# Both layer-norm applications moved from the Vector engine to the Scalar engine, with a per-row shift computed on GpSimd

A Trainium2 kernel in raw Bass, reviewed for correctness before it was run.

## The reference

~~~python
import numpy as np
import jax
import jax.numpy as jnp
def _softmax(x, axis=-1):
    return jax.nn.softmax(x, axis=axis)
def _gelu(x):
    return jax.nn.gelu(x, approximate=True)
def _silu(x):
    return jax.nn.silu(x)
def _sigmoid(x):
    return jax.nn.sigmoid(x)
def _layernorm(x, axis=-1, eps=1e-05):
    m = jnp.mean(x, axis=axis, keepdims=True)
    v = jnp.var(x, axis=axis, keepdims=True)
    return (x - m) / jnp.sqrt(v + eps)
def _scatter_add(tgt, idx, src, axis=0):
    return tgt.at[idx].add(src)
def _segment_sum(src, seg, n):
    return jax.ops.segment_sum(src, seg, n)
kernel_name = 'mk_seq_preln_d1_jaxref_r8_ceba30'
def setup_inputs(seed: int=0):
    np.random.seed(seed)
    _w = jnp.asarray
    def _L0_attn_setup():
        import jax, jax.numpy as jnp
        import numpy as np
        H = 16
        EPS_DEN = 1e-06
        def _decay_scan(x, decay, init):
            xT = jnp.moveaxis(x, 2, 0)
            def step(s, xt):
                s = decay * s + xt
                return (s, s)
            _, ys = jax.lax.scan(step, init, xT)
            return jnp.moveaxis(ys, 0, 2)
        def _phi(z):
            return jax.nn.elu(z) + 1.0
        def _reference_tuple_inner(x, w_qkv, w_out, decay_param):
            B, T, Hid = x.shape
            D = Hid // H
            qkv = x @ w_qkv
            q, k, v = jnp.split(qkv, 3, axis=-1)
            def to_bhtd(t):
                return t.reshape(B, T, H, D).transpose(0, 2, 1, 3)
            q = _phi(to_bhtd(q))
            k = _phi(to_bhtd(k))
            v = to_bhtd(v)
            decay = jax.nn.sigmoid(decay_param).reshape(1, H, 1)
            init = jnp.zeros((B, H, D), dtype=x.dtype)
            running_kv = _decay_scan(k * v, decay, init)
            running_ksum = _decay_scan(k, decay, init)
            den = jnp.clip(jnp.sum(q * running_ksum, axis=-1, keepdims=True), EPS_DEN, None)
            out = q * running_kv / den
            out = out.transpose(0, 2, 1, 3).reshape(B, T, Hid) @ w_out
            new_kv = running_kv[:, :, -1, :]
            new_ksum = running_ksum[:, :, -1, :]
            return (out, new_kv, new_ksum)
        key = jax.random.key(seed)
        k1, k2, k3 = jax.random.split(key, 3)
        x = jax.random.normal(k1, (2, 512, 256), dtype=jnp.float32)
        w_qkv = jax.random.normal(k2, (256, 768), dtype=jnp.float32) * 0.02
        w_out = jax.random.normal(k3, (256, 256), dtype=jnp.float32) * 0.02
        decay_param = jnp.full((H,), 0.95, dtype=jnp.float32)
        return {'x': x, 'w_qkv': w_qkv, 'w_out': w_out, 'decay_param': decay_param}
    _L0_attn_in = _L0_attn_setup()
    def _L0_ffn_setup():
        import jax, jax.numpy as jnp
        import numpy as np
        B, S, H = (1, 64, 256)
        I = 192
        E = 32
        K = 4
        SCALE = 1.8
        key = jax.random.key(seed)
        ks = jax.random.split(key, 9)
        init = lambda k, shape: jax.random.normal(k, shape, jnp.float32) * (1.0 / np.sqrt(shape[-1]))
        return {'x': jax.random.normal(ks[0], (B, S, H), jnp.float32), 'router_w': init(ks[1], (E, H)), 'router_b': jnp.zeros((E,), jnp.float32), 'gate_w': init(ks[2], (E, I, H)), 'up_w': init(ks[3], (E, I, H)), 'down_w': init(ks[4], (E, H, I)), 'shared_gate_w': init(ks[5], (I, H)), 'shared_up_w': init(ks[6], (I, H)), 'shared_down_w': init(ks[7], (H, I))}
    _L0_ffn_in = _L0_ffn_setup()
    _d = {'L0_attn_x': _L0_attn_in['x'], 'L0_attn_w_qkv': _L0_attn_in['w_qkv'], 'L0_attn_w_out': _L0_attn_in['w_out'], 'L0_attn_decay_param': _L0_attn_in['decay_param'], 'L0_ffn_router_w': _L0_ffn_in['router_w'], 'L0_ffn_router_b': _L0_ffn_in['router_b'], 'L0_ffn_gate_w': _L0_ffn_in['gate_w'], 'L0_ffn_up_w': _L0_ffn_in['up_w'], 'L0_ffn_down_w': _L0_ffn_in['down_w'], 'L0_ffn_shared_gate_w': _L0_ffn_in['shared_gate_w'], 'L0_ffn_shared_up_w': _L0_ffn_in['shared_up_w'], 'L0_ffn_shared_down_w': _L0_ffn_in['shared_down_w']}
    _x0 = _d['L0_attn_x']
    _d['L0_attn_x'] = jax.random.normal(jax.random.fold_in(jax.random.key(seed), 1), (8, 512, 256), dtype=_x0.dtype)
    del _x0
    return _d
def reference(L0_attn_x, L0_attn_w_qkv, L0_attn_w_out, L0_attn_decay_param, L0_ffn_router_w, L0_ffn_router_b, L0_ffn_gate_w, L0_ffn_up_w, L0_ffn_down_w, L0_ffn_shared_gate_w, L0_ffn_shared_up_w, L0_ffn_shared_down_w):
    def _L0_attn_ref(x, w_qkv, w_out, decay_param):
        import jax, jax.numpy as jnp
        import numpy as np
        H = 16
        EPS_DEN = 1e-06
        def _decay_scan(x, decay, init):
            xT = jnp.moveaxis(x, 2, 0)
            def step(s, xt):
                s = decay * s + xt
                return (s, s)
            _, ys = jax.lax.scan(step, init, xT)
            return jnp.moveaxis(ys, 0, 2)
        def _phi(z):
            return jax.nn.elu(z) + 1.0
        def _reference_tuple_inner(x, w_qkv, w_out, decay_param):
            B, T, Hid = x.shape
            D = Hid // H
            qkv = x @ w_qkv
            q, k, v = jnp.split(qkv, 3, axis=-1)
            def to_bhtd(t):
                return t.reshape(B, T, H, D).transpose(0, 2, 1, 3)
            q = _phi(to_bhtd(q))
            k = _phi(to_bhtd(k))
            v = to_bhtd(v)
            decay = jax.nn.sigmoid(decay_param).reshape(1, H, 1)
            init = jnp.zeros((B, H, D), dtype=x.dtype)
            running_kv = _decay_scan(k * v, decay, init)
            running_ksum = _decay_scan(k, decay, init)
            den = jnp.clip(jnp.sum(q * running_ksum, axis=-1, keepdims=True), EPS_DEN, None)
            out = q * running_kv / den
            out = out.transpose(0, 2, 1, 3).reshape(B, T, Hid) @ w_out
            new_kv = running_kv[:, :, -1, :]
            new_ksum = running_ksum[:, :, -1, :]
            return (out, new_kv, new_ksum)
        return _reference_tuple_inner(x, w_qkv, w_out, decay_param)[0]
    def _L0_ffn_ref(x, router_w, router_b, gate_w, up_w, down_w, shared_gate_w, shared_up_w, shared_down_w):
        import jax, jax.numpy as jnp
        import numpy as np
        B, S, H = (1, 64, 256)
        I = 192
        E = 32
        K = 4
        SCALE = 1.8
        b, s, h = x.shape
        xf = x.reshape(-1, h).astype(jnp.float32)
        logits = xf @ router_w.T + router_b
        top_vals, top_idx = jax.lax.top_k(logits, K)
        rw = jax.nn.softmax(top_vals, axis=-1) * SCALE
        combine = jnp.einsum('tke,tk->te', jax.nn.one_hot(top_idx, E, dtype=xf.dtype), rw)
        g = jax.nn.silu(jnp.einsum('th,eih->tei', xf, gate_w))
        u = jnp.einsum('th,eih->tei', xf, up_w)
        routed = jnp.einsum('tei,ehi,te->th', g * u, down_w, combine)
        sg = jax.nn.silu(xf @ shared_gate_w.T)
        su = xf @ shared_up_w.T
        shared = sg * su @ shared_down_w.T
        return (routed + shared).reshape(b, s, h)
    x = L0_attn_x
    x = x + _L0_attn_ref(_layernorm(x, axis=-1), L0_attn_w_qkv, L0_attn_w_out, L0_attn_decay_param)
    x = x + _L0_ffn_ref(_layernorm(x, axis=-1), L0_ffn_router_w, L0_ffn_router_b, L0_ffn_gate_w, L0_ffn_up_w, L0_ffn_down_w, L0_ffn_shared_gate_w, L0_ffn_shared_up_w, L0_ffn_shared_down_w)
    return x
_drawn_inputs = setup_inputs
def setup_inputs(seed=0):
    import zlib
    import numpy as np
    out = dict(_drawn_inputs(seed))
    spreads = {'L0_attn_decay_param': (0.949999988079071, 0.6), 'L0_ffn_router_b': (0.0, 0.1)}
    factors = {'L0_attn_w_qkv': 3.524, 'L0_attn_w_out': 3.43}
    for name, (base, spread) in spreads.items():
        noise = np.random.default_rng([zlib.crc32(name.encode()), seed]).standard_normal(out[name].shape)
        drawn = base * np.exp(spread * noise) if base else spread * noise
        out[name] = jnp.asarray(drawn.astype(out[name].dtype))
    for name, factor in factors.items():
        out[name] = (out[name] * factor).astype(out[name].dtype)
    return out
~~~

## The kernel before

This version passed the check below.

Parts that the change does not touch are left out, as marked.

~~~python
import concourse.bass as bass
from concourse import mybir
from contextlib import ExitStack
def moe_block(nc, x, w_qkv, w_out, decay_param, router_w, router_b, gate_w, up_w, down_w,
              shared_gate_w, shared_up_w, shared_down_w, w_late, out):
    f32, f16, i32, u32 = mybir.dt.float32, mybir.dt.float16, mybir.dt.int32, mybir.dt.uint32
    ALU = mybir.AluOpType
    ACT = mybir.ActivationFunctionType
    AX = mybir.AxisListType
    P = 128
    NB, S, H = x.shape
    T = NB * S
    NT = T // P
    TS = S // P
    HC = H // P
    HEADS = decay_param.shape[0]
    D = H // HEADS
    E, I, _ = gate_w.shape
    K = 4
    LN_EPS = 1e-5
    DEN_EPS = 1e-6
    IC = I - P
    GU = 2 * I
    GUW = HC * 2 * GU
    DNW = 4 * H
    EW = GUW + DNW
    NE = E + 1
    PREP = 3
    EARLY = PREP * NB
    ROUTED = T * K // P + E
    TILES = NT + ROUTED
    ROUND = 4
    DEEP = 16
    XG = 7
    BATCH = 8
    CAP = T + P
    ROW = 2 * H + 32
    ID_AT, SHARE_AT, EXP_AT = 2 * H, 2 * H + 8, 2 * H + 16
    SCALE = 1.8
    xv = x.rearrange("b (j p) h -> b p j h", p=P)
    ctx = ExitStack()
    with ctx:
        def sb(name, shape, dt):
            return ctx.enter_context(nc.sbuf_tensor(name, shape, dt))
        def ps(name, shape, dt=f32):
            return ctx.enter_context(nc.psum_tensor(name, shape, dt))
        def sem(name):
            return ctx.enter_context(nc.semaphore(name))
        ACCS = 3
        xrow = nc.dram_tensor("xrow_scratch", [T, ROW // 2], f32, kind="Internal").ap()
        xlist = nc.dram_tensor("xlist_scratch", [E * CAP + P, ROW // 2], f32, kind="Internal").ap()
        acc = [nc.dram_tensor(f"acc{n}_scratch", [T + P, H], f32, kind="Internal").ap() for n in range(ACCS)]
# ... lines 53 to 58 left out
        W = sb("W", [P, NE * EW], f16)
        LATE = (NE - EARLY) * EW // 2
        late = W[:, EARLY * EW:NE * EW].bitcast(f32)
        ARENA = 8448
# ... lines 63 to 75 left out
        kv = [carve(S) for _ in range(HC)]
        kphi = [carve(S) for _ in range(HC)]
        qks = [carve(S) for _ in range(HC)]
        qphi = [carve(S) for _ in range(HC)]
        ksum = [carve(S) for _ in range(HC)]
        kvsum = [carve(S) for _ in range(HC)]
        attn_words = carve(HC * S)
        attnT = attn_words.rearrange("p (c t) -> p c t", c=HC)
        rden_rows = attn_words.rearrange("p (j h) -> p j h", j=TS)
        xn = carve(TS * H).rearrange("p (j h) -> p j h", j=TS)
        blockones_at = carve(P)
        rden = carve(TS * HEADS)
        carve = carver(arena, ARENA)
        gu_nat = carve(PREP * 3 * H).rearrange("p (e m h) -> p e m h", e=PREP, m=3)
        dn_nat = carve(PREP * HC * (I + IC)).rearrange("p (e c i) -> p e c i", e=PREP, c=HC)
        row_words = carve(TS * H).rearrange("p (j h) -> p j h", j=TS)
        rows = row_words.bitcast(f16)
        x_sb = [carve(TS * H).rearrange("p (j h) -> p j h", j=TS) for _ in range(2)]
        x1_sb = carve(TS * H).rearrange("p (j h) -> p j h", j=TS)
        xn2 = x1_sb
        xT2 = [carve(H).bitcast(f16).rearrange("p (s c t) -> p s c t", s=2, c=HC) for _ in range(2)]
        LW = GUW // 2 + DNW // 2
        carve = carver(arena, ARENA)
        STAGES = 2
        stage = [carve(LW) for _ in range(STAGES)]
# ... lines 101 to 108 left out
        STAGED = PREP * (3 * H + HC * (I + IC))
# ... lines 110 to 148 left out
        LISTS = 4
# ... lines 150 to 180 left out
        wstage_loaded = sem("wstage_loaded")
        x1_stored = sem("x1_stored")
        xrow_stored = sem("xrow_stored")
        setup_pool = sem("setup_pool")
        consts_made = sem("consts_made")
        setup_mm = sem("setup_mm")
        setup_act = sem("setup_act")
        setup_dve = sem("setup_dve")
        ln_stats = [sem(f"ln_stats{n}") for n in range(2)]
        ln_aggr = [sem(f"ln_aggr{n}") for n in range(2)]
        ln_vare = [sem(f"ln_vare{n}") for n in range(2)]
        ln_rstd = [sem(f"ln_rstd{n}") for n in range(2)]
        xn_ready = sem("xn_ready")
        xn_transposed = sem("xn_transposed")
        xnT_ready = sem("xnT_ready")
        k_ready, q_ready, v_ready = sem("k_ready"), sem("q_ready"), sem("v_ready")
        k_acted, q_acted = sem("k_acted"), sem("q_acted")
        kphi_done, kv_done, ksum_done = sem("kphi_done"), sem("kv_done"), sem("ksum_done")
        qphi_done, kvsum_done = sem("qphi_done"), sem("kvsum_done")
        qks_done, qkv_done = sem("qks_done"), sem("qkv_done")
        den_ready = sem("den_ready")
        den_clipped, den_inverted = sem("den_clipped"), sem("den_inverted")
        rden_spread, rden_turned = sem("rden_spread"), sem("rden_turned")
        attn_done = sem("attn_done")
        proj_ready = sem("proj_ready")
# ... lines 206 to 251 left out
        IN_WINDOW = tiles_listed(NB)[-1] + 1
# ... lines 253 to 266 left out
        SLOTS = [("prep", n) for n in range(3)] + [("xn", c) for c in range(HC)] + [("prep", n) for n in range(3, 6)] \
            + [("xn2", j) for j in range(TS)] + [("prep", n) for n in range(6, 9)]
        assert len(SLOTS) == 15
        ORDER = [("rank", 0)] + SLOTS
# ... lines 271 to 284 left out
        def wait_bank(eng, kind, n, st):
# ... lines 286 to 291 left out
            if bank_at(kind, n) < HC:
                eng.wait_ge(*evacuated("xn", bank_at(kind, n), -1))
        def load_experts(eng, b):
            q0 = 0
            if b == 0:
                q0 = 1
                for src, dst in ((shared_gate_w[0:P], gu_nat[:, 0, 0]), (shared_gate_w[P:I], gu_nat[0:IC, 0, 1]),
                                 (shared_up_w[0:P - IC], gu_nat[IC:P, 0, 1]), (shared_up_w[P - IC:I], gu_nat[:, 0, 2]),
                                 (shared_down_w.rearrange("(c p) i -> p c i", p=P), dn_nat[:, 0, :, 0:I]),
                                 (shared_down_w[:, P:I].rearrange("(c p) i -> p c i", p=P), dn_nat[:, 0, :, I:I + IC])):
                    eng.dma_start(dst, src).then_inc(wstage_loaded, 16)
            e = PREP * b - 1 + q0
            which = slice(e, e + PREP - q0)
            for src, dst in ((gate_w[which, 0:P], gu_nat[:, q0:PREP, 0]), (gate_w[which, P:I], gu_nat[0:IC, q0:PREP, 1]),
                             (up_w[which, 0:P - IC], gu_nat[IC:P, q0:PREP, 1]), (up_w[which, P - IC:I], gu_nat[:, q0:PREP, 2])):
                eng.dma_start(dst, src.rearrange("e p h -> p e h")).then_inc(wstage_loaded, 16)
            for q in range(q0, PREP):
                down = down_w[e + q - q0]
# ... lines 310 to 313 left out
        LATE_N = NE - EARLY
        def late_tile(t):
            return (t - 5) // 3 if 5 <= t < 5 + 3 * LATE_N and (t - 5) % 3 == 0 else None
        WS = 256.0
        @block.sync
        def _(sp):
# ... lines 320 to 358 left out
            FIRST = XG
# ... lines 360 to 365 left out
            def step(st):
# ... lines 367 to 372 left out
                if b == NB:
                    sp.wait_ge(xn_ready, TS * NB)
                    for t in range(FIRST):
                        load_tile(t)
                if st.past:
                    store_payload(b - 2)
                if st.before:
                    sp.wait_ge(x1_done, 2 * b)
                    sp.dma_start(x1_v[b - 1], x1_sb).then_inc(x1_stored, 16)
                    sp.wait_ge(split_done, 2 * b)
                    sp.dma_start(xrow_v[b - 1][:, :, 0:H], row_words).then_inc(xrow_stored, 16)
                if st.now:
                    if not st.before:
                        sp.wait_ge(setup_mm, 1)
                    sp.dma_start(x1_sb, xv[b]).then_inc(residual_loaded, 16)
                if b >= 3:
                    for j in tiles_listed(b)[3:]:
# ... lines 390 to 399 left out
            AHEAD = XG - 1
# ... lines 401 to 445 left out
        def _(pool):
            nc.gpsimd.memset(ident32[:, :], 0.0).then_inc(setup_pool, 1)
            nc.gpsimd.memset(row_words, 0.0).then_inc(zeros_made, 1)
            nc.gpsimd.memset(headsel, 0.0).then_inc(setup_pool, 1)
            nc.gpsimd.memset(ones_row, 1.0).then_inc(consts_made, 1)
            nc.gpsimd.memset(mhalf[:, :], -0.5).then_inc(consts_made, 1)
            nc.gpsimd.memset(eps[:, :], LN_EPS).then_inc(consts_made, 1)
            pool.wait_ge(setup_pool, 2)
            nc.gpsimd.affine_select(out=ident32[:, :], in_=ident32[:, :], compare_op=ALU.not_equal, fill=1.0,
                                    base=0, pattern=[[-1, P]], channel_multiplier=1).then_inc(consts_made, 1)
            hv = headsel.rearrange("p (h d) -> p h d", d=D)
            nc.gpsimd.affine_select(out=hv, in_=hv, compare_op=ALU.not_equal, fill=1.0,
                                    base=0, pattern=[[-1, HEADS], [0, D]], channel_multiplier=1).then_inc(consts_made, 1)
            pool.wait_ge(consts_made, 5)
            nc.gpsimd.tensor_copy(ident16[:, :], ident32[:, :]).then_inc(consts_made, 1)
            nc.gpsimd.iota(iota_i, [[1, E]], base=0, channel_multiplier=0).then_inc(setup_pool, 1)
            nc.gpsimd.iota(tiles_i[:, 0:2], [[P, 2]], base=0, channel_multiplier=1).then_inc(setup_pool, 1)
            nc.gpsimd.memset(before[:, :], 1.0).then_inc(setup_pool, 1)
            nc.gpsimd.memset(payload, 0.0).then_inc(route_made, 1)
            nc.gpsimd.memset(one16[:, :], 1.0).then_inc(route_made, 1)
            nc.gpsimd.memset(one[:, :], 1.0).then_inc(route_made, 1)
            nc.gpsimd.memset(seen[0][:, :], 0.0).then_inc(route_made, 1)
            pool.wait_ge(setup_pool, 5)
            nc.gpsimd.tensor_copy(iota_e[:, :], iota_i).then_inc(route_made, 1)
            nc.gpsimd.tensor_copy(row[:, :], tiles_i[:, 0:2]).then_inc(route_made, 1)
            nc.gpsimd.affine_select(out=before[:, :], in_=before[:, :], compare_op=ALU.is_ge, fill=0.0,
                                    base=-1, pattern=[[1, P]], channel_multiplier=-1).then_inc(route_made, 1)
            def k_sum_product(b, c):
                pool.wait_ge(qphi_done, HC * b + c + 1)
                pool.wait_ge(ksum_done, HC * b + c + 1)
                nc.gpsimd.tensor_tensor(qks[c], qphi[c], ksum[c], ALU.mult).then_inc(qks_done, 1)
            def kv_sum_product(b, c):
                pool.wait_ge(kvsum_done, HC * b + c + 1)
                nc.gpsimd.tensor_tensor(kvsum[c], qphi[c], kvsum[c], ALU.mult).then_inc(qkv_done, 1)
            def root(n, b):
                pool.wait_ge(ln_aggr[n], TS * b + TS)
                nc.gpsimd.tensor_tensor(vare[n][:, :], mv[n][:, :, 1], eps[:, :], ALU.add).then_inc(ln_vare[n], 1)
                pool.wait_ge(ln_vare[n], b + 1)
                nc.gpsimd.tensor_tensor(rstd[n][:, :], vare[n][:, :], mhalf[:, :], ALU.pow).then_inc(ln_rstd[n], 1)
            def list_rows(j, which=range(K)):
                for k in which:
                    if k == 0:
                        pool.wait_ge(list_loaded[j % LISTS], 16 * (j // LISTS + 1))
                        pool.wait_ge(dest_done, j // TS + 1)
                    n = K * j + k
                    nc.gpsimd.indirect_dma_start(xlist[:, :], bass.IndirectOffsetOnAxis(ap=dest[:, n:n + 1], axis=0),
                                                 list_row[j % LISTS][:, :], None).then_inc(rows_listed[j % LISTS], 16)
            def number_rows(b):
                if b >= 1:
                    pool.wait_ge(pay_stored, 16 * b)
                nc.gpsimd.iota(ids, [[P, TS], [0, 1]], base=P * TS * b, channel_multiplier=1).then_inc(ids_made, 1)
            def step(st):
                b = st.b
                if b == NB:
                    pool.wait_ge(prep_transposed, 9 * NB)
                    nc.gpsimd.memset(pad_row, 0.0).then_inc(setup_pool, 1)
                    pool.wait_ge(setup_pool, 6)
                    nc.gpsimd.iota(pad_row[:, ID_AT // 2:ID_AT // 2 + 1].bitcast(i32), [[0, 1]], base=T, channel_multiplier=1).then_inc(pads_ready, 1)
                def list_some(a, z):
                    for n in range(a, min(z, K * len(tiles_listed(b)))):
# ... lines 506 to 511 left out
                list_some(3, 6)
                if st.now:
                    k_sum_product(b, 0)
                list_some(6, 8)
                if st.before:
                    root(1, b - 1)
                if st.now:
                    kv_sum_product(b, 0)
                list_some(8, 9)
                if st.before:
                    for h in range(2):
                        part = slice(2 * h, 2 * h + 2)
                        pool.wait_ge(hi_done, 2 * (b - 1) + h + 1)
                        nc.gpsimd.tensor_tensor(rows[:, part, H:2 * H], xn2[:, part], rows[:, part, 0:H], ALU.subtract).then_inc(split_done, 1)
                list_some(9, 12)
                if st.now:
                    k_sum_product(b, 1)
                    kv_sum_product(b, 1)
                list_some(12, 20)
            root(0, 0)
            steps(step)
            number_rows(NB - 1)
            for j in range(IN_WINDOW, NT):
                list_rows(j)
            pool.wait_ge(x1_stored, 16 * NB)
            pool.wait_ge(dump_stored, 16 * 2)
            pool.wait_ge(zeros_stored, 16 * (NB + 1))
            for t in range(NT - ROUND, NT):
                pool.wait_ge(*y_sent(t))
            for t in range(NT, TILES):
                pool.wait_ge(token_copied, t - NT + 1)
                pool.wait_ge(y_done, t + 1)
                if t - ACCS >= NT:
                    pool.wait_ge(*y_sent(t - ACCS))
                nc.gpsimd.indirect_dma_start(acc[t % ACCS][:, :], bass.IndirectOffsetOnAxis(ap=token[:, (t - NT) % DEEP:(t - NT) % DEEP + 1], axis=0),
                                             y_sb[t % ROUND], None, compute_op=ALU.add).then_inc(y_stored[t % ROUND], 16)
        @block.scalar
        def _(act):
            act.dma_start(decay_in[:, :], decay_param.rearrange("(h o) -> h o", o=1)).then_inc(consts_loaded, 16)
            act.dma_start(rb_row, router_b.rearrange("(o e) -> o e", o=1)).then_inc(consts_loaded, 16)
            act.dma_start(rw_nat, router_w).then_inc(consts_loaded, 16)
            act.dma_start(wout_sb, w_out.rearrange("(c p) n -> p c n", p=P)).then_inc(wattn_loaded, 16)
            act.wait_ge(setup_mm, 1)
            nc.scalar.activation(decay[:, :], psK[:, 0:HC], ACT.Exp, scale=-1.0).then_inc(setup_act, 1)
            nc.scalar.activation(blockones, psQ[:, 0:P], ACT.Copy).then_inc(setup_act, 1)
            nc.scalar.activation(rb[:, :], psV[:, 0:E], ACT.Copy).then_inc(setup_act, 1)
            nc.scalar.activation(rwT[:, :, 0, :], psD[:, 0, 0:HC * E].rearrange("p (c e) -> p c e", c=HC), ACT.Copy).then_inc(setup_act, 1)
            def act_tile(t):
                if t == 0:
                    share_out(NB - 1)
                if a_tile(t):
                    act.wait_ge(gu_ready, t + 1)
                    nc.scalar.activation(gate[t % 2], psG[t % 2][:, 0:I], ACT.Silu, scale=1 / WS).then_inc(silu_done, 1)
                if a_tile(t - 1):
                    u = (t - 1) % 2
                    act.wait_ge(a_turned, t)
                    nc.scalar.activation(aT_hi[u], psA[u][:, 0:P], ACT.Copy).then_inc(aT_hi_done, 1)
                    nc.scalar.activation(aT_tail[u][0:IC], psA[u][0:IC, P:2 * P], ACT.Copy).then_inc(aT_hi_done, 1)
                if a_tile(t - 2):
                    if t == 2:
                        act.wait_ge(xrow_stored, 16 * NB)
                    act.wait_ge(y_ready, t - 1)
                    if t - 2 >= ROUND:
                        act.wait_ge(*y_sent(t - 2 - ROUND))
                    if routed_tile(t - 2):
                        act.wait_ge(share_picked, t - 2 - NT + 1)
                        nc.scalar.activation(y_sb[(t - 2) % ROUND], psY[t % 2], ACT.Copy, scale=share[:, (t - 2 - NT) % DEEP:(t - 2 - NT) % DEEP + 1]).then_inc(y_done, 1)
                    else:
                        nc.scalar.activation(y_sb[(t - 2) % ROUND], psY[t % 2], ACT.Copy, scale=1 / WS).then_inc(y_done, 1)
                n = late_tile(t)
                if n is not None:
                    act.wait_ge(late_loaded[n % STAGES], 16 * (n // STAGES + 1))
                    if n == 0:
                        act.wait_ge(proj_ready, 2 * NB)
                        act.wait_ge(attn_done, HC * NB)
                    hi, _ = late_gu(n)
                    nc.scalar.activation(hi, stage[n % STAGES][:, 0:GUW // 2].rearrange("p (h n) -> p h n", h=HC), ACT.Copy, scale=WS).then_inc(late_hi, 1)
                    hi, _ = late_dn(n)
                    nc.scalar.activation(hi, stage[n % STAGES][:, GUW // 2:LW], ACT.Copy, scale=WS).then_inc(late_hi, 1)
            def share_out(b):
                act.wait_ge(share_shifted, b + 1)
                nc.scalar.activation(shares, shares, ACT.Exp).then_inc(share_exp, 1)
            def xn_out(b):
                for c in range(HC):
                    act.wait_ge(xn_transposed, HC * b + c + 1)
                    nc.scalar.activation(xnT[:, c, :], bank_of("xn", c)[:, :], ACT.Copy).then_inc(xnT_ready, 1)
            def prep_out(b, n):
                act.wait_ge(prep_transposed, 9 * b + n + 1)
                dst, _, width = w_halves(PREP * b + n // 3, n % 3)
                nc.scalar.activation(dst, bank_of("prep", n)[:, 0:width], ACT.Copy, scale=WS).then_inc(prep_hi, 1)
            def k_parts(b, c):
                act.wait_ge(k_ready, HC * b + c + 1)
                nc.scalar.activation(kv[c], psK[:, :], ACT.Exp)
                nc.scalar.activation(kphi[c], psK[:, :], ACT.Relu).then_inc(k_acted, 1)
            def q_parts(b, c):
                act.wait_ge(q_ready, HC * b + c + 1)
                nc.scalar.activation(qks[c], psQ[:, :], ACT.Exp)
                nc.scalar.activation(qphi[c], psQ[:, :], ACT.Relu).then_inc(q_acted, 1)
            def step(st):
                b = st.b
                if st.before and st.after:
                    act.wait_ge(xn_ready, TS * b)
                    act.dma_start(x_sb[(b + 1) % 2], xv[b + 1]).then_inc(x_loaded[(b + 1) % 2], 16)
                if st.now:
                    k_parts(b, 0)
                if st.before:
                    act.wait_ge(den_inverted, b)
                    nc.scalar.activation(attn_words.rearrange("p (n d) -> p n d", d=D), rden[:, :].unsqueeze(2).to_broadcast([P, TS * HEADS, D]), ACT.Copy).then_inc(rden_spread, 1)
                if st.now:
                    q_parts(b, 0)
                if st.past:
                    share_out(b - 2)
                if st.now:
                    k_parts(b, 1)
                if st.now:
                    prep_out(b, 0)
                    q_parts(b, 1)
                    prep_out(b, 1)
                    prep_out(b, 2)
                if st.before:
                    if b == 1:
                        act.wait_ge(zeros_stored, 16 * (NB + 1))
                    else:
                        act.wait_ge(xrow_stored, 16 * (b - 1))
                    for h in range(2):
                        act.wait_ge(xn2_ready, TS * (b - 1) + 2 * h + 2)
                        nc.scalar.activation(rows[:, 2 * h:2 * h + 2, 0:H], xn2[:, 2 * h:2 * h + 2], ACT.Copy).then_inc(hi_done, 1)
                if st.after:
                    xn_out(b + 1)
                if st.now:
                    prep_out(b, 3)
                    prep_out(b, 4)
                    prep_out(b, 5)
                if st.before:
                    for j in range(TS):
                        act.wait_ge(xn2_transposed, TS * (b - 1) + j + 1)
                        nc.scalar.activation(xT2[j % 2].rearrange("p s c t -> p (s c t)"),
                                             bank_of("xn2", j)[:, 0:H].bitcast(f16), ACT.Copy).then_inc(xT2_ready, 1)
                if st.now:
                    for n in range(6, 9):
                        prep_out(b, n)
            xn_out(0)
            steps(step)
            for t in range(TILES + 2):
                act_tile(t)
        @block.vector
        def _(dve):
            def norm_stats(n, src, b):
                for j in range(TS):
                    nc.vector.bn_stats(stats[n][:, j], src[:, j]).then_inc(ln_stats[n], 1)
                wait_apart(dve, ln_stats[n], TS * b + TS)
                for j in range(TS):
                    nc.vector.bn_aggr(mv[n][:, j], stats[n][:, j]).then_inc(ln_aggr[n], 1)
            dve.wait_ge(x_loaded[0], 16)
            norm_stats(0, x_sb[0], 0)
            dve.wait_ge(setup_act, 4)
            nc.vector.tensor_scalar(decay[:, :], decay[:, :], 1.0, None, ALU.add).then_inc(setup_dve, 1)
            nc.vector.tensor_tensor(rwT[:, :, 1, :], psD[:, 0, 0:HC * E].rearrange("p (c e) -> p c e", c=HC),
                                    rwT[:, :, 0, :], ALU.subtract).then_inc(setup_dve, 1)
            dve.wait_ge(setup_dve, 2)
            nc.vector.memset(logits[:, :, :], 0.0).then_inc(logits_done, 1)
            nc.vector.reciprocal(decay[:, :], decay[:, :]).then_inc(setup_dve, 1)
            dve.wait_ge(setup_dve, 3)
            def norm(n, dst, src, b, done):
                dve.wait_ge(ln_rstd[n], b + 1)
                for j in range(TS):
                    nc.vector.tensor_scalar(dst[:, j], src[:, j], mv[n][:, j, 0:1], rstd[n][:, j:j + 1],
                                            ALU.subtract, ALU.mult).then_inc(done, 1)
            def phi(b, c):
                n = HC * b + c
                dve.wait_ge(k_acted, n + 1)
                nc.vector.scalar_tensor_tensor(kphi[c], kv[c], 1.0, kphi[c], ALU.min, ALU.add).then_inc(kphi_done, 1)
                dve.wait_ge(q_acted, n + 1)
                nc.vector.scalar_tensor_tensor(qphi[c], qks[c], 1.0, qphi[c], ALU.min, ALU.add).then_inc(qphi_done, 1)
                dve.wait_ge(kphi_done, n + 1)
                nc.vector.tensor_tensor_scan(ksum[c], decay[:, c:c + 1].to_broadcast([P, S]), kphi[c], 0.0, ALU.mult, ALU.add).then_inc(ksum_done, 1)
            def k_times_v(b, c):
                dve.wait_ge(v_ready, HC * b + c + 1)
                if not (isinstance(b, int) and b == 0):
                    dve.wait_ge(attn_done, HC * b)
                nc.vector.tensor_tensor(kv[c], psV[:, :], kphi[c], ALU.mult).then_inc(kv_done, 1)
            def kv_sum(b, c):
                dve.wait_ge(kv_done, HC * b + c + 1)
                nc.vector.tensor_tensor_scan(kvsum[c], decay[:, c:c + 1].to_broadcast([P, S]), kv[c], 0.0, ALU.mult, ALU.add).then_inc(kvsum_done, 1)
            def prep_out(b, n):
                dve.wait_ge(prep_hi, 9 * b + n + 1)
                hi, dst, width = w_halves(PREP * b + n // 3, n % 3)
                nc.vector.scalar_tensor_tensor(dst, bank_of("prep", n)[:, 0:width], WS, hi, ALU.mult, ALU.subtract).then_inc(prep_lo, 1)
            def step(st):
                b = st.b
                if st.before:
                    dve.wait_ge(den_ready, b)
                    nc.vector.tensor_scalar(rden[:, :], psD[:, 0, 0:TS * HEADS], DEN_EPS, None, ALU.max).then_inc(den_clipped, 1)
                    dve.wait_ge(den_clipped, b)
                    nc.vector.reciprocal(rden[:, :], rden[:, :]).then_inc(den_inverted, 1)
# ... lines 707 to 712 left out
                if st.before:
                    for c in range(HC):
                        if c == 0:
                            dve.wait_ge(rden_turned, b)
                            dve.wait_ge(qkv_done, HC * b)
                        nc.vector.tensor_tensor(attnT[:, c, :], kvsum[c], psD[:, c, :], ALU.mult).then_inc(attn_done, 1)
                if st.now:
                    phi(b, 0)
                    k_times_v(b, 0)
                if st.past:
                    place(b - 2)
                if st.before:
                    for h in range(2):
                        if h == 0:
                            dve.wait_ge(residual_loaded, 16 * b)
                        dve.wait_ge(proj_ready, 2 * (b - 1) + h + 1)
                        nc.vector.tensor_tensor(x1_sb[:, 2 * h:2 * h + 2], psD[:, h, :].rearrange("p (j h) -> p j h", h=H),
                                                x1_sb[:, 2 * h:2 * h + 2], ALU.add).then_inc(x1_done, 1)
                    dve.wait_ge(x1_done, 2 * b)
                    norm_stats(1, x1_sb, b - 1)
                if st.after:
                    dve.wait_ge(xn_transposed, HC * b + HC)
                    norm(0, xn, x_sb[(b + 1) % 2], b + 1, xn_ready)
                if st.now:
                    kv_sum(b, 0)
                if st.now:
                    prep_out(b, 0)
                if st.before:
                    dve.wait_ge(x1_stored, 16 * b)
                    norm(1, xn2, x1_sb, b - 1, xn2_ready)
                if st.now:
                    for n in range(1, 6):
                        prep_out(b, n)
                    phi(b, 1)
                    k_times_v(b, 1)
                    kv_sum(b, 1)
                if st.before:
                    dve.wait_ge(logits_ready, TS * b)
                    nc.vector.tensor_tensor(logits[:, :, :], psD[:, 0, 0:TS * E].rearrange("p (j e) -> p j e", e=E),
                                            rb[:, :].unsqueeze(1).to_broadcast([P, TS, E]), ALU.add).then_inc(logits_done, 1)
                if st.now:
                    for n in range(6, 9):
# ... lines 755 to 767 left out
            def choose(b):
                v = nc.vector
                if b >= 1:
                    dve.wait_ge(pay_stored, 16 * b)
                v.tensor_tensor(shares, top8[:, :, 0:K], top8[:, :, 0:1].to_broadcast([P, TS, K]), ALU.subtract).then_inc(share_shifted, 1)
                dve.wait_ge(topi_done, TS * (b + 1))
                v.tensor_copy(row_experts, idx8[:, :, 0:K]).then_inc(exps_done, 1)
# ... lines 775 to 788 left out
            def place(b):
                v = nc.vector
                dve.wait_ge(rank_ready, b + 1)
                v.tensor_tensor(ranked_v, picks_v, bank_of("rank", 0)[:, 0:TS * E].rearrange("p (j e) -> p j e", j=TS).unsqueeze(2).to_broadcast([P, TS, K, E]),
                                ALU.mult).then_inc(picks_ranked, 1)
                dve.wait_ge(picks_ranked, b + 1)
                v.tensor_reduce(rank[:, :], ranked.rearrange("p (n e) -> p n e", e=E), AX.X, ALU.add).then_inc(rank_done, 1)
                dve.wait_ge(rank_done, b + 1)
                v.scalar_tensor_tensor(dest[:, TS * K * b:TS * K * (b + 1)].rearrange("p (j k) -> p j k", k=K), row_experts, float(CAP), rank[:, :].rearrange("p (j k) -> p j k", k=K),
                                       ALU.mult, ALU.add).then_inc(dest_done, 1)
                dve.wait_ge(share_exp, b + 1)
                link(v.tensor_reduce(share_sum[:, :], shares, AX.X, ALU.add))
                link(v.reciprocal(share_sum[:, :], share_sum[:, :]))
                v.scalar_tensor_tensor(shares, shares, SCALE / WS, share_sum[:, :].unsqueeze(2).to_broadcast([P, TS, K]),
                                       ALU.mult, ALU.mult).then_inc(share_done, 1)
            def count_tiles():
                v = nc.vector
                dve.wait_ge(counts_ready, 1)
                link(v.tensor_copy(counts[:, :], psD[:, 0, 0:E]))
                v.scalar_tensor_tensor(pad_i[:, :], iota_e[0:1, :], float(CAP), counts[0:1, :], ALU.mult, ALU.add).then_inc(pads_ready, 1)
                link(v.tensor_scalar(tiles_i[:, :], counts[:, :], float(P - 1), None, ALU.add))
            def end_tiles():
# ... lines 811 to 819 left out
            def place_tiles():
# ... lines 821 to 823 left out
                link(v.tensor_scalar(first_row[:, :], owner[:, :], float(CAP), None, ALU.mult))
                v.scalar_tensor_tensor(first_row[:, :], first[:, :], float(P), first_row[:, :], ALU.mult, ALU.add).then_inc(owner_done, 1)
            def tables_out():
                v = nc.vector
                dve.wait_ge(owner_turned, 1)
                link(v.tensor_copy(owner_all[:, :], psD[:, 0, 0:ROUTED]))
                v.tensor_scalar(owner_i[:, :], owner_all[0:1, :], float(E - 1), float(EW), ALU.min, ALU.mult).then_inc(tables_done, 1)
                v.tensor_copy(row_i[:, :], psD[0:1, 0, ROUTED:2 * ROUTED]).then_inc(tables_done, 1)
            def turn_out(t):
# ... lines 833 to 844 left out
            def dve_tile(t):
# ... lines 846 to 853 left out
                if a_tile(t):
                    dve.wait_ge(silu_done, t + 1)
                    nc.vector.scalar_tensor_tensor(act32[t % 2], psG[t % 2][:, I:GU], 1 / WS, gate[t % 2], ALU.mult, ALU.mult).then_inc(a_done, 1)
                if a_tile(t - 1):
                    u = (t - 1) % 2
                    dve.wait_ge(aT_hi_done, 2 * t)
                    nc.vector.tensor_tensor(aT_lo[u], psA[u][:, 0:P], aT_hi[u], ALU.subtract)
                    nc.vector.tensor_tensor(aT_tail[u][IC:P], psA[u][0:IC, P:2 * P], aT_tail[u][0:IC], ALU.subtract).then_inc(aT_lo_done, 1)
                if t == 0:
                    place(NB - 1)
# ... lines 864 to 866 left out
                    end_tiles()
                if t in (3, 4):
                    own_tiles(t - 3)
                if t == 5:
                    place_tiles()
                n = late_tile(t)
                if n is not None:
                    dve.wait_ge(late_hi, 2 * n + 2)
                    hi, lo = late_gu(n)
                    nc.vector.scalar_tensor_tensor(lo, stage[n % STAGES][:, 0:GUW // 2].rearrange("p (h n) -> p h n", h=HC), WS, hi, ALU.mult, ALU.subtract)
                    hi, lo = late_dn(n)
                    nc.vector.scalar_tensor_tensor(lo, stage[n % STAGES][:, GUW // 2:LW], WS, hi, ALU.mult, ALU.subtract).then_inc(late_lo, 1)
            norm(0, xn, x_sb[0], 0, xn_ready)
            dve.wait_ge(route_made, 7)
            steps(step)
            for t in range(TILES + 1):
                dve_tile(t)
            for b in range(NB):
                dve.wait_ge(sums_loaded[b], 16 * ACCS)
                nc.vector.tensor_tensor(sums[b][0], sums[b][0], sums[b][1], ALU.add).then_inc(pairs_added, 1)
                dve.wait_ge(pairs_added, b + 1)
                nc.vector.tensor_tensor(sums[b][0], sums[b][0], sums[b][2], ALU.add).then_inc(sums_added, 1)
        @block.tensor
        def _(pe):
            pe.wait_ge(consts_made, 6)
# ... lines 892 to 899 left out
            def xn_in(b):
                pe.wait_ge(xn_ready, TS * b + TS)
                for c in range(HC):
                    for j in range(TS):
                        last = nc.tensor.transpose(bank_of("xn", c)[:, j * P:(j + 1) * P], xn[:, j, c * P:(c + 1) * P], ident32[:, :])
                    last.then_inc(xn_transposed, 1)
            def prep_in(st, n):
                if n == 0:
# ... lines 908 to 957 left out
            def pe_tile(t):
# ... lines 959 to 991 left out
                if a_tile(t - 2):
# ... lines 993 to 997 left out
                    last.then_inc(y_ready, 1)
            def project(dst, st, c, which, acted, ready):
                n = HC * st.b + c
                if not (isinstance(n, int) and n == 0):
# ... lines 1002 to 1090 left out
_INS = ['L0_attn_x', 'L0_attn_w_qkv', 'L0_attn_w_out', 'L0_attn_decay_param', 'L0_ffn_router_w', 'L0_ffn_router_b',
        'L0_ffn_gate_w', 'L0_ffn_up_w', 'L0_ffn_down_w', 'L0_ffn_shared_gate_w', 'L0_ffn_shared_up_w', 'L0_ffn_shared_down_w']
_OUTS = [((8, 512, 256), 'float32')]
# ... lines 1094 to 1099 left out
def kernel(**inputs):
# ... lines 1101 to 1108 left out
    for name in _INS + ['w_late']:
        a = _np.ascontiguousarray(given[name])
        arrays[f"in_{name}_dram"] = a
        args.append(nc.dram_tensor(f"in_{name}_dram", a.shape, _mybir.dt.from_np(a.dtype), kind="ExternalInput").ap())
    for i, (shape, dtype) in enumerate(_OUTS):
        dt = _mybir.dt.from_np(_np.dtype(dtype))
        args.append(nc.dram_tensor(f"out_{i}_dram", shape, dt, kind="ExternalOutput").ap())
# ... lines 1116 to 1120 left out
~~~

## The change

The change takes the two layer-norm apply passes off the Vector engine, which is busy in the attention and weight-split steps. GpSimd now computes `shift = -mean * rstd` beside `rstd`, and the Scalar engine applies `rstd * x + shift` as one Identity activation per 128-row tile. For the second norm, the Scalar engine writes the fp16 high half of the row directly from `x1_sb` and then normalises `x1_sb` in place. GpSimd still subtracts the two to get the low half.

~~~diff
--- before.py
+++ after.py
@@ -84,8 +84,9 @@
         rden_rows = attn_words.rearrange("p (j h) -> p j h", j=TS)
         xn = carve(TS * H).rearrange("p (j h) -> p j h", j=TS)
         blockones_at = carve(P)
         rden = carve(TS * HEADS)
+        shift = [carve(TS) for _ in range(2)]
         carve = carver(arena, ARENA)
         gu_nat = carve(PREP * 3 * H).rearrange("p (e m h) -> p e m h", e=PREP, m=3)
         dn_nat = carve(PREP * HC * (I + IC)).rearrange("p (e c i) -> p e c i", e=PREP, c=HC)
         row_words = carve(TS * H).rearrange("p (j h) -> p j h", j=TS)
@@ -189,8 +190,10 @@
         ln_stats = [sem(f"ln_stats{n}") for n in range(2)]
         ln_aggr = [sem(f"ln_aggr{n}") for n in range(2)]
         ln_vare = [sem(f"ln_vare{n}") for n in range(2)]
         ln_rstd = [sem(f"ln_rstd{n}") for n in range(2)]
+        ln_less = [sem(f"ln_less{n}") for n in range(2)]
+        ln_shift = [sem(f"ln_shift{n}") for n in range(2)]
         xn_ready = sem("xn_ready")
         xn_transposed = sem("xn_transposed")
         xnT_ready = sem("xnT_ready")
         k_ready, q_ready, v_ready = sem("k_ready"), sem("q_ready"), sem("v_ready")
@@ -479,10 +482,14 @@
                 nc.gpsimd.tensor_tensor(kvsum[c], qphi[c], kvsum[c], ALU.mult).then_inc(qkv_done, 1)
             def root(n, b):
                 pool.wait_ge(ln_aggr[n], TS * b + TS)
                 nc.gpsimd.tensor_tensor(vare[n][:, :], mv[n][:, :, 1], eps[:, :], ALU.add).then_inc(ln_vare[n], 1)
+                nc.gpsimd.tensor_scalar(shift[n], mv[n][:, :, 0], -1.0, None, ALU.mult).then_inc(ln_less[n], 1)
                 pool.wait_ge(ln_vare[n], b + 1)
                 nc.gpsimd.tensor_tensor(rstd[n][:, :], vare[n][:, :], mhalf[:, :], ALU.pow).then_inc(ln_rstd[n], 1)
+                pool.wait_ge(ln_less[n], b + 1)
+                pool.wait_ge(ln_rstd[n], b + 1)
+                nc.gpsimd.tensor_tensor(shift[n], shift[n], rstd[n][:, :], ALU.mult).then_inc(ln_shift[n], 1)
             def list_rows(j, which=range(K)):
                 for k in which:
                     if k == 0:
                         pool.wait_ge(list_loaded[j % LISTS], 16 * (j // LISTS + 1))
@@ -520,9 +527,9 @@
                 list_some(8, 9)
                 if st.before:
                     for h in range(2):
                         part = slice(2 * h, 2 * h + 2)
-                        pool.wait_ge(hi_done, 2 * (b - 1) + h + 1)
+                        pool.wait_ge(xn2_ready, TS * (b - 1) + 2 * h + 2)
                         nc.gpsimd.tensor_tensor(rows[:, part, H:2 * H], xn2[:, part], rows[:, part, 0:H], ALU.subtract).then_inc(split_done, 1)
                 list_some(9, 12)
                 if st.now:
                     k_sum_product(b, 1)
@@ -590,8 +597,14 @@
                     nc.scalar.activation(hi, stage[n % STAGES][:, GUW // 2:LW], ACT.Copy, scale=WS).then_inc(late_hi, 1)
             def share_out(b):
                 act.wait_ge(share_shifted, b + 1)
                 nc.scalar.activation(shares, shares, ACT.Exp).then_inc(share_exp, 1)
+            def norm_in(b):
+                act.wait_ge(ln_shift[0], b + 1)
+                if b >= 1:
+                    act.wait_ge(xn_transposed, HC * b)
+                for j in range(TS):
+                    nc.scalar.activation(xn[:, j], x_sb[b % 2][:, j], ACT.Identity, bias=shift[0][:, j:j + 1], scale=rstd[0][:, j:j + 1]).then_inc(xn_ready, 1)
             def xn_out(b):
                 for c in range(HC):
                     act.wait_ge(xn_transposed, HC * b + c + 1)
                     nc.scalar.activation(xnT[:, c, :], bank_of("xn", c)[:, :], ACT.Copy).then_inc(xnT_ready, 1)
@@ -622,8 +635,10 @@
                 if st.past:
                     share_out(b - 2)
                 if st.now:
                     k_parts(b, 1)
+                if st.after:
+                    norm_in(b + 1)
                 if st.now:
                     prep_out(b, 0)
                     q_parts(b, 1)
                     prep_out(b, 1)
@@ -632,11 +647,13 @@
                     if b == 1:
                         act.wait_ge(zeros_stored, 16 * (NB + 1))
                     else:
                         act.wait_ge(xrow_stored, 16 * (b - 1))
-                    for h in range(2):
-                        act.wait_ge(xn2_ready, TS * (b - 1) + 2 * h + 2)
-                        nc.scalar.activation(rows[:, 2 * h:2 * h + 2, 0:H], xn2[:, 2 * h:2 * h + 2], ACT.Copy).then_inc(hi_done, 1)
+                    act.wait_ge(ln_shift[1], b)
+                    act.wait_ge(x1_stored, 16 * b)
+                    for j in range(TS):
+                        nc.scalar.activation(rows[:, j, 0:H], x1_sb[:, j], ACT.Identity, bias=shift[1][:, j:j + 1], scale=rstd[1][:, j:j + 1]).then_inc(hi_done, 1)
+                        nc.scalar.activation(xn2[:, j], x1_sb[:, j], ACT.Identity, bias=shift[1][:, j:j + 1], scale=rstd[1][:, j:j + 1]).then_inc(xn2_ready, 1)
                 if st.after:
                     xn_out(b + 1)
                 if st.now:
                     prep_out(b, 3)
@@ -649,8 +666,9 @@
                                              bank_of("xn2", j)[:, 0:H].bitcast(f16), ACT.Copy).then_inc(xT2_ready, 1)
                 if st.now:
                     for n in range(6, 9):
                         prep_out(b, n)
+            norm_in(0)
             xn_out(0)
             steps(step)
             for t in range(TILES + 2):
                 act_tile(t)
@@ -671,13 +689,8 @@
             dve.wait_ge(setup_dve, 2)
             nc.vector.memset(logits[:, :, :], 0.0).then_inc(logits_done, 1)
             nc.vector.reciprocal(decay[:, :], decay[:, :]).then_inc(setup_dve, 1)
             dve.wait_ge(setup_dve, 3)
-            def norm(n, dst, src, b, done):
-                dve.wait_ge(ln_rstd[n], b + 1)
-                for j in range(TS):
-                    nc.vector.tensor_scalar(dst[:, j], src[:, j], mv[n][:, j, 0:1], rstd[n][:, j:j + 1],
-                                            ALU.subtract, ALU.mult).then_inc(done, 1)
             def phi(b, c):
                 n = HC * b + c
                 dve.wait_ge(k_acted, n + 1)
                 nc.vector.scalar_tensor_tensor(kphi[c], kv[c], 1.0, kphi[c], ALU.min, ALU.add).then_inc(kphi_done, 1)
@@ -729,18 +742,12 @@
                         nc.vector.tensor_tensor(x1_sb[:, 2 * h:2 * h + 2], psD[:, h, :].rearrange("p (j h) -> p j h", h=H),
                                                 x1_sb[:, 2 * h:2 * h + 2], ALU.add).then_inc(x1_done, 1)
                     dve.wait_ge(x1_done, 2 * b)
                     norm_stats(1, x1_sb, b - 1)
-                if st.after:
-                    dve.wait_ge(xn_transposed, HC * b + HC)
-                    norm(0, xn, x_sb[(b + 1) % 2], b + 1, xn_ready)
                 if st.now:
                     kv_sum(b, 0)
                 if st.now:
                     prep_out(b, 0)
-                if st.before:
-                    dve.wait_ge(x1_stored, 16 * b)
-                    norm(1, xn2, x1_sb, b - 1, xn2_ready)
                 if st.now:
                     for n in range(1, 6):
                         prep_out(b, n)
                     phi(b, 1)
@@ -875,9 +882,8 @@
                     hi, lo = late_gu(n)
                     nc.vector.scalar_tensor_tensor(lo, stage[n % STAGES][:, 0:GUW // 2].rearrange("p (h n) -> p h n", h=HC), WS, hi, ALU.mult, ALU.subtract)
                     hi, lo = late_dn(n)
                     nc.vector.scalar_tensor_tensor(lo, stage[n % STAGES][:, GUW // 2:LW], WS, hi, ALU.mult, ALU.subtract).then_inc(late_lo, 1)
-            norm(0, xn, x_sb[0], 0, xn_ready)
             dve.wait_ge(route_made, 7)
             steps(step)
             for t in range(TILES + 1):
                 dve_tile(t)
~~~

## The check

The check is the build for the chip, then a run in the instruction-level simulator with its race detector on. The run must end, and the outputs must be finite and agree with the reference within bounds. The ways it can end:

A. it passes
B. a data race: two accesses to the same memory (SBUF, PSUM or DRAM) that nothing orders, a PSUM bank conflict among them
C. a semaphore race: a wait that different increments can meet, or an increment or clear that is not ordered with a wait and can change what the wait sees
D. deadlock or hang: instructions wait on each other for ever, whether the build finds the cycle, the simulator stops, or the run times out
E. NaN or inf turns up in an output or on the way
F. wrong values: finite, but they differ from the reference by more than the check allows
G. a read of memory that was never written or still holds another tile's data, or an access out of bounds
H. the build refuses the kernel: no space, an operand or instruction that the hardware rules do not allow, or a check of the builder such as low-precision accumulation
I. the chip stops the program with an error

## The review, before the run

The main risk is what the removed Vector instructions ordered. The old `norm` waited on `ln_rstd[n]` and then read `mv` and `rstd` on the Vector engine. The next `norm_stats` therefore followed both GpSimd's reads of `mv` and the last use of `rstd`. `mv`, `rstd`, `vare` and the new `shift` have one copy per norm, not one per block, so some other chain must now supply that order.

**Norm 0, blocks 2 and later.** In step b >= 1 the Vector engine's statistics for block b+1 need `x_loaded`. That DMA is issued by ACT after `xn_out(b)` has waited on `xn_transposed`, which needs all four `xn_ready` of `norm_in(b)`. That in turn needs `ln_shift[0] >= b+1`. GpSimd's reads of `mv[0]` and ACT's reads of `shift[0]` and `rstd[0]` are thus finished before they are overwritten. Safe.

**Norm 0, block 0 to block 1.** This place deserves the least trust.
- ACT loads only blocks 2 to 7 (`if st.before and st.after`). Block 1's load is in no visible ACT code and needs no free buffer, so it is presumably an initial load.
- The block 1 statistics must sit in the left-out lines just before the `attnT` multiply, since every other place ahead of the old `norm(0, ...)` is visible.
- In step 0 the Vector engine has by then waited only on `x_loaded`, `ln_stats[0]`, `setup_act`, `setup_dve` and `route_made` 7.
- All seven `route_made` increments precede `root(0, 0)` in GpSimd's stream, so none shows that `root(0, 0)` has run.
- The deleted prelude line `norm(0, xn, x_sb[0], 0, xn_ready)` was what waited for `ln_rstd[0] >= 1`.

Two conflicts follow.
- `bn_aggr` for block 1 writes `mv[0]` with nothing ordering it after GpSimd's reads of `mv[n][:, :, 1]` and `mv[n][:, :, 0]` in `root(0, 0)`.
- The only wait on another engine in GpSimd's `root(0, 1)` is `ln_aggr[0] >= 8`; it rewrites `vare[0]`, `shift[0]` and `rstd[0]`. ACT's `norm_in(0)` may still be reading `shift[0][:, j:j + 1]` and `rstd[0][:, j:j + 1]`. GpSimd waits on neither `xn_ready` nor `xn_transposed` there.

Four short activations may happen to finish first, so the values could come out right. The accesses are still unordered.

**Norm 1.** The next `norm_stats(1, ...)` needs `residual_loaded`. SP issues that load after `split_done`, which needs `xn2_ready`, which needs ACT past `ln_shift[1]`. `mv[1]`, `shift[1]` and `rstd[1]` are therefore ordered on every trip.

**In-place `xn2`.** ACT waits `x1_stored` 16*b and `ln_shift[1]`, writes the high half, then overwrites `x1_sb`. GpSimd waits `xn2_ready` at 4(b-1)+2h+2, and the high half comes earlier in the same ACT stream. Safe.

**Counts.** `xn_ready` and `xn2_ready` still rise by 4 per block. `hi_done` now rises by 4 rather than 2, and its only visible waiter was changed. `ln_less` and `ln_shift` rise by 1 per block and the waits match.

**`xn` reuse.** `norm_in(b)` waits `xn_transposed` HC*b. The `x_sb` refill waits `xn_ready` TS*b, which now counts the ACT reads. Safe.

**Space.** `late` holds 9*2560/2 = 11520 words. The visible carves total 8384 and `shift` adds 8. If the hidden ones are the qkv weights, output weights and `xnT` (3072), it fits. Late expert weights overwrite `shift` only after ACT has finished the steps.

**Deadlock.** `norm_in(b+1)` depends on GpSimd's early `root(0, b+1)` and on Vector work that needs only earlier ACT work. No cycle found.

**Operands and numerics.** Identity with [P, 1] fp32 scale and bias is allowed, as the Trainium skill's "ScalarE: Activation LUTs" states. `x*rstd - mean*rstd` in fp32 is accurate enough, and the high half and `xn2` use the same inputs.

Chances: A 11%, B 77%, C 1%, D 2%, E 1%, F 4%, G 1%, H 3%, I 0%.

Forecast: B

## The result

The version failed with a data race.

~~~text
RaceCondition: Single-core race (core 0)
WRITE(mv0) without proper synchronization with prior op READ(mv0) which is Pool instruction #25, but this WRITE is only synchronized with Pool instructions through #24.
Prior Instruction I-2252 :  PL TensorTensor wait:S[ln_aggr0]>=4 out=[dt.float32@vare0_set:[[4, 128], [1, 4]]] in=[dt.float32@mv0_set+1:[[8, 128], [2, 4]], dt.float32@eps_set:[[4, 128], [1, 4]]] op=AluOpType.add  update:S[ln_vare0]++1
Current Instruction I-6198 : DVE BNStatsAggregate out=[dt.float32@mv0_set:[[8, 128], [1, 2]]] in=[dt.float32@stats0_set:[[24, 128], [1, 6]]]  update:S[ln_aggr0]++1
~~~

## The repair

A later version passed the same check. Against the failing version:

~~~diff
--- before.py
+++ after.py
@@ -477,18 +477,20 @@
                 pool.wait_ge(qphi_done, HC * b + c + 1)
                 pool.wait_ge(ksum_done, HC * b + c + 1)
                 nc.gpsimd.tensor_tensor(qks[c], qphi[c], ksum[c], ALU.mult).then_inc(qks_done, 1)
             def kv_sum_product(b, c):
                 pool.wait_ge(kvsum_done, HC * b + c + 1)
                 nc.gpsimd.tensor_tensor(kvsum[c], qphi[c], kvsum[c], ALU.mult).then_inc(qkv_done, 1)
             def root(n, b):
                 pool.wait_ge(ln_aggr[n], TS * b + TS)
                 nc.gpsimd.tensor_tensor(vare[n][:, :], mv[n][:, :, 1], eps[:, :], ALU.add).then_inc(ln_vare[n], 1)
+                if b >= 1:
+                    pool.wait_ge((xn_ready, xn2_ready)[n], TS * b)
                 nc.gpsimd.tensor_scalar(shift[n], mv[n][:, :, 0], -1.0, None, ALU.mult).then_inc(ln_less[n], 1)
                 pool.wait_ge(ln_vare[n], b + 1)
                 nc.gpsimd.tensor_tensor(rstd[n][:, :], vare[n][:, :], mhalf[:, :], ALU.pow).then_inc(ln_rstd[n], 1)
                 pool.wait_ge(ln_less[n], b + 1)
                 pool.wait_ge(ln_rstd[n], b + 1)
                 nc.gpsimd.tensor_tensor(shift[n], shift[n], rstd[n][:, :], ALU.mult).then_inc(ln_shift[n], 1)
             def list_rows(j, which=range(K)):
                 for k in which:
                     if k == 0:
@@ -672,18 +674,20 @@
             steps(step)
             for t in range(TILES + 2):
                 act_tile(t)
         @block.vector
         def _(dve):
             def norm_stats(n, src, b):
                 for j in range(TS):
                     nc.vector.bn_stats(stats[n][:, j], src[:, j]).then_inc(ln_stats[n], 1)
                 wait_apart(dve, ln_stats[n], TS * b + TS)
+                if b >= 1:
+                    dve.wait_ge(ln_shift[n], b)
                 for j in range(TS):
                     nc.vector.bn_aggr(mv[n][:, j], stats[n][:, j]).then_inc(ln_aggr[n], 1)
             dve.wait_ge(x_loaded[0], 16)
             norm_stats(0, x_sb[0], 0)
             dve.wait_ge(setup_act, 4)
             nc.vector.tensor_scalar(decay[:, :], decay[:, :], 1.0, None, ALU.add).then_inc(setup_dve, 1)
             nc.vector.tensor_tensor(rwT[:, :, 1, :], psD[:, 0, 0:HC * E].rearrange("p (c e) -> p c e", c=HC),
                                     rwT[:, :, 0, :], ALU.subtract).then_inc(setup_dve, 1)
             dve.wait_ge(setup_dve, 2)
~~~

## Which parts matter

Each of these was run through the same check:

- only the part of the repair at lines 486 to 486 (from `nc.gpsimd.tensor_scalar(shift[n], mv[n][:, :, 0], -1.0, None, ALU.mult`) of the failing version: failed with a data race, as before
- only the part of the repair at lines 681 to 681 (from `for j in range(TS):`) of the failing version: failed with a data race ("RaceCondition: Single-core race (core 0) / WRITE(W) without proper synchronization with prior op READ(W) which is Activation instruction #9, but this WRITE is only synchronized with Activation instructions through #8. / Prior Instruction I-3934 : ACT Activation wait:S[ln_shift0]>=1 out=[dt.float32@W_set+40960:[[42240, 128], [1, 256]]] in=[dt.float32@arena_set+4864:[[8448, 128], [1, 256]], dt.float32@W_set+42176:[[42240, 128], [1, 1]], dt.float32@rstd0_set:[[4, 128], [1, 1]], 0] func=ActivationFunctionType.Identity  update:S[xn_ready]++1")

## Why

The fault is a write-after-read order that the deleted Vector code supplied for `mv` and `rstd`, and that the new code neither replaced nor gave to the new `shift`. `mv`, `vare`, `rstd` and `shift` have one copy per norm, used again for every block.

**The reported race.** The prior read is `PL TensorTensor wait:S[ln_aggr0]>=4`, with `mv0` as input and `vare0` as output. `root` waits `TS * b + TS`, so the value 4 means b = 0. This is the first instruction of `root(0, 0)`, on GpSimd.

The current instruction is a Vector `BNStatsAggregate` into `mv0` at offset 0, which is j = 0 of `norm_stats(0, ...)`. A write for block 2 or later follows an `x_sb` load that ACT issues after its wait on `ln_shift[0]`, so it would be synchronized with GpSimd past #25. The write is therefore block 1's aggregate. Its call lies in left-out lines.

Before the change, the Vector stream ran `norm(0, xn, x_sb[0], 0, xn_ready)` ahead of `steps(step)`. That function began with `dve.wait_ge(ln_rstd[n], b + 1)`. The `ln_rstd` increment comes after the GpSimd read of `mv` in `root(0, 0)`, so the wait ordered that read before block 1's aggregate.

With the line deleted, the last visible wait on GpSimd ahead of that aggregate is `dve.wait_ge(route_made, 7)`. The last `route_made` increment comes from the `affine_select` on `before`, and the next GpSimd instruction in the code is in `root(0, 0)`. That agrees with "only synchronized with Pool instructions through #24" against a read at #25.

**The second race behind it.** `root(0, 1)` rewrites `shift[0]` and `rstd[0]`, and the only wait on another engine inside it is `ln_aggr[0] >= 8`. ACT's `norm_in(0)` may still be reading them.

The run with only the Vector wait shows this. Its prior instruction is the ACT Identity waiting `ln_shift0>=1`, which reads `W_set+42176`. `late` starts at word 24 * 2560 / 2 = 30720 of W, so this is word 11456 of `late`, the first column of `shift[0]`. The printed message does not name the writer. By the code it is most likely the `tensor_scalar` into `shift[n]` in `root(0, 1)`, whose call is in left-out lines. The message's "through #8" fits the wait `dve.wait_ge(setup_act, 4)`: four DMA starts and four setup activations precede `norm_in(0)` in the ACT stream.

**The repair.** Both added waits are needed, and the runs of parts decide this.
- `dve.wait_ge(ln_shift[n], b)` holds block b's aggregates until `root(n, b - 1)` has finished. Its last instruction comes after both reads of `mv`. Without this wait the check still failed with a data race.
- `pool.wait_ge((xn_ready, xn2_ready)[n], TS * b)` holds the rewrite of `shift` until ACT's normalising activations of the previous block (four for norm 0, eight for norm 1) are done. The rewrite of `rstd` follows in the same GpSimd stream and is covered too. Without this wait the ACT read of `shift[0]` raced.

Both are true orderings on completed reads, so they cure the fault rather than hide it. `vare` is rewritten before the new GpSimd wait, which is harmless because in the code shown only GpSimd reads it, and GpSimd has already waited on `ln_rstd[n]`, which the reading instruction increments.

The in-place `xn2`, the changed `hi_done` counts and the `split_done` wait have nothing to do with the fault. The repair leaves them alone.

**Not settled.** No run separates norm 0 from norm 1, or block 1 from later blocks. By the visible waits on `residual_loaded` and the ACT-issued `x_sb` loads, the repair seems redundant there (not run). A repair limited to `n == 0` and `b == 1` is also not run.

## On a chip

It could do harm: the Trainium skill's "Trainium Architecture — The Big Picture" says the engines run in parallel, ordered only by semaphores, and calls unsynchronised access to the same memory a real hazard. If the order went the wrong way, rows of block 0 could be normalised with block 1's mean or deviation and give finite wrong values with no error. No run on a chip is shown, and short GpSimd reads may often finish in time.

## The review in hindsight

The review forecast B and named both conflicts that the runs later showed. The step that decided it was asking what the deleted prelude line had ordered: "The deleted prelude line `norm(0, xn, x_sb[0], 0, xn_ready)` was what waited for `ln_rstd[0] >= 1`." It also listed what the Vector engine still waited on and noted that every `route_made` increment precedes `root(0, 0)`. The tool's pair, a read by `root(0, 0)` and a later aggregate into `mv[0]`, is its first conflict.

The run with half the repair shows its second, on `shift[0]`. The review treated it as separate from the first, and the repair indeed needed two waits.

It had to infer the place of block 1's statistics from left-out lines, said so, and the message is consistent with that place. Its guess of 3072 hidden words before `shift` also holds: `shift[0]` sits at word 11456 of `late`, which is 8384 + 3072. The claims that norm 1 and later blocks are ordered were not tested apart. No real flaw shows.

## What to carry to other kernels

When work moves from one engine to another, list every wait in the deleted code and ask which later instructions of that engine relied on it through program order. For each single-copy buffer, name the wait that holds the next write until the last read by each engine has finished, and check the first trips separately, because steady-state chains may not yet exist there. A new reader engine needs an ordering that covers its own reads: here the wait that protected `mv` did nothing for `shift`.
